# Eight-layer linear-attention transformer with feed-forward blocks and routed experts

A Trainium2 kernel in raw Bass, and a series of changes to it. Each change is traced through the code, then its result is given.

The kernel carries eight halves of 512 tokens through eight layers and then through eight experts. Each layer has four slots of two halves, and slot s overlaps attention for slot s with the feed-forward of slot s - 1 and the second norm of slot s - 2. PE does the products and transposes into eight PSUM banks, ACT does the exponentials, GELU and norm scaling, DVE does the sums, masks and moments, and Pool does the inverse deviations, residual rows and weight preparation, while SP loads weights. Every engine runs its own program, with layer 0 and the last layer unrolled around a `Fori` loop. Semaphores that rise once per tile order the engines, and `upto(l, s, h)` gives the count for a tile, with `base=8` where eight starting tiles were counted first.

## The inputs

The reference program's inputs, by name, type and shape:

~~~text
L0_attn_x: float32 [16, 256, 128]
L0_attn_Wq: float32 [8, 128, 128]
L0_attn_bq: float32 [8, 128]
L0_attn_Wk: float32 [8, 128, 128]
L0_attn_bk: float32 [8, 128]
L0_attn_Wv: float32 [8, 128, 128]
L0_attn_bv: float32 [8, 128]
L0_attn_Wo: float32 [8, 128, 128]
L0_attn_bo: float32 [8, 128]
L0_attn_g1: float32 [8, 128]
L0_attn_be1: float32 [8, 128]
L0_attn_g2: float32 [8, 128]
L0_attn_be2: float32 [8, 128]
L0_attn_W1: float32 [8, 128, 512]
L0_attn_c1: float32 [8, 512]
L0_attn_W2: float32 [8, 512, 128]
L0_attn_c2: float32 [8, 128]
L0_attn_gf: float32 [128]
L0_attn_bef: float32 [128]
L0_ffn_gamma: float32 [128]
L0_ffn_beta: float32 [128]
L0_ffn_router_w: float32 [8, 128]
L0_ffn_W1: float32 [8, 128, 512]
L0_ffn_W2: float32 [8, 512, 128]
~~~

## The kernel

This version passes the check below. Parts that the changes do not touch are left out, as marked.

~~~python
from contextlib import ExitStack
import numpy as np
import concourse.bass as bass
from concourse import mybir
F32 = mybir.dt.float32
F32R = mybir.dt.float32r
ALU = mybir.AluOpType
ACT = mybir.ActivationFunctionType
AX = mybir.AxisListType
P = 128
LAYERS = 8
EXPERTS = 8
HEADS, HEAD = 16, 8
FF = 4
HALVES = 8
T = 4
N = T * P
SLOTS = HALVES // 2
QKV = 3 * P
NORMS = 10
EPS = 1e-5
DEN_EPS = 1e-6
INV_TEMP = 1.0 / 1.5
KVW = P + HEADS
VW = P + 2
C_GIN, C_BIN = 0, 8
C_G1, C_B1 = 16, 24
C_BQ = 32
C_C1 = 40
C_GAMMA, C_BETA = 72, 73
C_END = 74
ROWS = 8
R_GIN, R_BIN, R_BO = 0, 1, 2
R_G1, R_B1, R_C2 = 3, 4, 5
R_BK = 6
def wait(eng, sem, count):
    if not isinstance(count, int) or count > 0:
        eng.wait_ge(sem, count)
def wait_apart(eng, sem, count, passed):
    wait(eng, sem, count)
    if not isinstance(count, int):
        eng.sem_inc(passed, 1)
def upto(l, s, h, per=1, base=0):
    return l * (HALVES * per) + per * (2 * s + h + 1 + base)
def build(nc, x, rows, cols, wqkv, wo, w1, w2, router, out):
    ctx = ExitStack()
    with ctx:
        def sb(name, shape, dt=F32):
            return ctx.enter_context(nc.sbuf_tensor(name, shape, dt))
        def sem(name):
            return ctx.enter_context(nc.semaphore(name))
        bank = [ctx.enter_context(nc.psum_tensor("ps01", [P, 2, 512], F32)),
                ctx.enter_context(nc.psum_tensor("ps23", [P, 2, 512], F32)),
                ctx.enter_context(nc.psum_tensor("ps45", [P, 2, 512], F32)),
                ctx.enter_context(nc.psum_tensor("ps67", [P, 2, 512], F32))]
        def ps(b):
            return bank[b // 2][:, b % 2, :]
# ... lines 58 to 158 left out
        LAST = LAYERS - 1
# ... lines 160 to 163 left out
        def _(sp):
            def load_raw(l):
                if not isinstance(l, int) or l > 0:
                    wait_apart(sp, qkv_scaled, l * 8, sp_passed)
                    wait_apart(sp, w1_scaled, l * 8, sp_passed)
                    wait_apart(sp, bias_mm, l * 8, sp_passed)
                sp.dma_start(raw_qkv[:, :], wqkv[bass.ds(l, 1)].rearrange("l p n -> (l p) n")).then_inc(raw_in, 16)
                sp.dma_start(raw_w1[:, :], w1[bass.ds(l, 1)].rearrange("l p n -> (l p) n")).then_inc(raw_in, 16)
            def set_qkv(l):
                wait_apart(sp, qkv_split, l * 8 + 8, sp_passed)
                wait_apart(sp, kvp_mm, upto(l, -1, 1), sp_passed)
                sp.dma_start(this_qkv[:, :, :].bitcast(F32), next_qkv[:, :, :].bitcast(F32)).then_inc(qkv_in, 16)
            def set_wo(l):
                wait_apart(sp, wo_mm, upto(l, -1, 1), sp_passed)
                sp.dma_start(this_wo[:, :], wo[bass.ds(l, 1)].rearrange("l p n -> (l p) n")).then_inc(wo_in, 16)
            def set_w1(l):
                wait_apart(sp, w1_split, l * 8 + 8, sp_passed)
                wait_apart(sp, w1_mm, upto(l, -1, 1, per=FF), sp_passed)
                sp.dma_start(this_w1[:, :, :].bitcast(F32), next_w1[:, :, :].bitcast(F32)).then_inc(w1_in, 16)
            def set_w2(l):
                wait_apart(sp, w2_mm, upto(l, -1, 1), sp_passed)
                sp.dma_start(this_w2[:, :, :],
                             w2[bass.ds(l, 1)].rearrange("l (c p) n -> (l p) c n", p=P)).then_inc(w2_in, 16)
            def load_rows(l):
                wait_apart(sp, rows_summed, l * 8, sp_passed)
                sp.dma_start(row[:, bass.ds(l, 1)].rearrange("p l r n -> p (l r n)"),
                             rows[bass.ds(l, 1)].rearrange("l n -> (l n)").partition_broadcast(P)).then_inc(row_in, 16)
# ... lines 191 to 213 left out
            for e in range(EXPERTS):
# ... lines 215 to 221 left out
                if e == 1:
                    wait(sp, w2_mm, upto(LAST, SLOTS - 1, 1))
                if e >= 2:
                    wait(sp, down_mm[e % 2], HALVES * (e // 2))
# ... lines 226 to 232 left out
        def _(pool):
# ... lines 234 to 241 left out
            pool.wait_ge(const_step, 7)
            g.affine_select(out=ident[:, :], in_=ident[:, :], compare_op=ALU.not_equal, fill=1.0, base=0,
                            pattern=[[-1, P]], channel_multiplier=1).then_inc(const_step, 1)
            same = mask[:, 0:P].rearrange("p (a b) -> p a b", b=HEAD)
            g.affine_select(out=same, in_=same, compare_op=ALU.is_ge, fill=0.0, base=0,
                            pattern=[[-HEAD, HEADS], [0, HEAD]], channel_multiplier=1).then_inc(const_step, 1)
            memb = mask[:, P:KVW]
            g.affine_select(out=memb, in_=memb, compare_op=ALU.is_ge, fill=0.0, base=0,
                            pattern=[[-HEAD, HEADS]], channel_multiplier=1).then_inc(const_step, 1)
            g.affine_select(out=tri[:, :, :], in_=tri[:, :, :], compare_op=ALU.is_gt, fill=0.0, base=0,
                            pattern=[[1, EXPERTS], [-1, EXPERTS]], channel_multiplier=0).then_inc(const_step, 1)
            pool.wait_ge(const_step, 11)
            g.affine_select(out=same, in_=same, compare_op=ALU.is_ge, fill=0.0, base=HEAD - 1,
                            pattern=[[HEAD, HEADS], [0, HEAD]], channel_multiplier=-1).then_inc(const_step, 1)
            g.affine_select(out=memb, in_=memb, compare_op=ALU.is_ge, fill=0.0, base=HEAD - 1,
                            pattern=[[HEAD, HEADS]], channel_multiplier=-1).then_inc(const_step, 1)
            pool.wait_ge(const_step, 13)
            g.memset(var[0][:, :], 0.0).then_inc(const_done, 1)
            def scale_qkv(l):
                wait_apart(pool, raw_in, l * 32 + 32, pool_passed)
# ... lines 262 to 271 left out
            def split_qkv(l):
                wait_apart(pool, qkv_scaled, l * 8 + 8, pool_passed)
                wait_apart(pool, qkv_in, l * 16, pool_passed)
                g.tensor_scalar(next_qkv[:, 0, :], scaled_qkv[:, :], 1.0, 0.0, ALU.mult, ALU.add).then_inc(qkv_split, 4)
                wait_apart(pool, qkv_split, l * 8 + 4, pool_passed)
                g.tensor_tensor(next_qkv[:, 1, :], scaled_qkv[:, :], next_qkv[:, 0, :].bitcast(F32),
                                ALU.subtract).then_inc(qkv_split, 4)
            def scale_w1(l):
                wait_apart(pool, raw_in, l * 32 + 32, pool_passed)
                wait_apart(pool, w1_split, l * 8, pool_passed)
                g.tensor_copy(gain1[:, :], col[:, bass.ds(l + C_G1, 1)]).then_inc(gain1_done, 8)
                wait_apart(pool, gain1_done, l * 8 + 8, pool_passed)
                g.tensor_scalar(scaled_w1[:, :], raw_w1[:, :], gain1[:, :], 0.0,
                                ALU.mult, ALU.add).then_inc(w1_scaled, 8)
            def hi_w1(l):
                wait_apart(pool, w1_scaled, l * 8 + 8, pool_passed)
                wait_apart(pool, w1_in, l * 16, pool_passed)
                g.tensor_scalar(next_w1[:, 0, :], scaled_w1[:, :], 1.0, 0.0, ALU.mult, ALU.add).then_inc(w1_split, 4)
            def lo_w1(l):
                wait_apart(pool, w1_split, l * 8 + 4, pool_passed)
                g.tensor_tensor(next_w1[:, 1, :], scaled_w1[:, :], next_w1[:, 0, :].bitcast(F32),
                                ALU.subtract).then_inc(w1_split, 4)
# ... lines 294 to 302 left out
            def inv_std1(l, s, h):
                inv_std(h, mv1_done, var1_done, pow1_done, rstd1_done, upto(l, s, h), x1_done, upto(l, s - 1, h))
            def inv_std2(l, s, h):
                inv_std(2 + h, mv2_done, var2_done, pow2_done, rstd2_done, upto(l, s, h, base=8),
                        x2_done, upto(l, s - 1, h, base=8))
            def rows_of(kind, l):
                return row[:, bass.ds(l, 1), kind, :].to_broadcast([P, T, P])
            def sum_rows(l):
                wait(pool, row_in, l * 16 + 16)
                for kind, other in ((R_BIN, R_BO), (R_B1, R_C2)):
                    r = row[:, bass.ds(l, 1), kind, :]
                    if not isinstance(l, int):
                        pool.sem_inc(pool_passed, 1)
                    g.tensor_tensor(r, r, row[:, bass.ds(l, 1), other, :], ALU.add).then_inc(rows_summed, 4)
            def resid_f(l, s, h, lw):
                wait_apart(pool, x1_done, upto(l, s, h), pool_passed)
                wait_apart(pool, s2_done, upto(l, s - 1, h), pool_passed)
                g.tensor_tensor(res_f[h][:, :, :], s1[h][:, :, :], rows_of(R_G1, lw), ALU.mult).then_inc(resf_mul, 1)
                wait_apart(pool, resf_mul, upto(l, s, h), pool_passed)
                g.tensor_tensor(res_f[h][:, :, :], res_f[h][:, :, :], rows_of(R_B1, lw), ALU.add).then_inc(resf_done, 1)
            def resid_a(l, s, h, lw):
                u = (2 * s + h) % HALVES
                wait_apart(pool, x2_done, upto(l, s, h, base=8), pool_passed)
                wait_apart(pool, s1_done, upto(l, s, h), pool_passed)
                g.tensor_tensor(res_a[:, u], s2[h][:, :, :], rows_of(R_GIN, lw), ALU.mult).then_inc(resa_mul, 1)
                wait_apart(pool, resa_mul, upto(l, s, h, base=8), pool_passed)
                g.tensor_tensor(res_a[:, u], res_a[:, u], rows_of(R_BIN, lw), ALU.add).then_inc(resa_done, 1)
            def prep_router():
                pool.wait_ge(router_in, 16)
                g.tensor_scalar(r_sc[:, :], r_raw[:, :], col[:, C_GAMMA:C_GAMMA + 1], 0.0, ALU.mult, ALU.add).then_inc(r_prep, 1)
                pool.wait_ge(r_prep, 1)
                g.tensor_scalar(r_hi[:, :], r_sc[:, :], 1.0, 0.0, ALU.mult, ALU.add).then_inc(r_prep, 1)
                pool.wait_ge(r_prep, 2)
                g.tensor_tensor(r_lo[:, :], r_sc[:, :], r_hi[:, :].bitcast(F32), ALU.subtract).then_inc(r_prep, 1)
                wait(pool, bias_mm, LAYERS * 8)
                wait(pool, boff_done, LAYERS * 8)
                g.tensor_scalar(boff[:, :], ones[:, :], col[:, C_BETA:C_BETA + 1], 0.0, ALU.mult, ALU.add).then_inc(r_prep, 1)
            def prep_expert(e, until_scaled=None):
                dst = w1_set[e % 2]
                if until_scaled is not False:
                    wait(pool, raw_in, 32 * LAYERS + 16 * (e + 1))
                    wait(pool, w1_split, LAYERS * 8)
# ... lines 345 to 352 left out
                elif e == 1:
                    wait(pool, w1_mm, upto(LAST, SLOTS - 1, 1, per=FF))
                else:
                    wait(pool, up_mm[e % 2], FF * HALVES * (e // 2))
# ... lines 357 to 360 left out
            def start(s):
                for h in two:
                    inv_std2(-1, s, h)
            def start_resid(s):
                for h in two:
                    resid_a(-1, s, h, 0)
            pool.wait_ge(col_in, 16)
            scale_qkv(0)
# ... lines 369 to 378 left out
            def slot(l, s, first, last):
                p1, p2 = not first or s >= 1, not first or s >= 2
                lw1 = l if s >= 1 else l - 1
                lw2 = l if s >= 2 else l - 1
                if p1:
                    inv_std1(l, s - 1, 0)
                    inv_std1(l, s - 1, 1)
                    resid_f(l, s - 1, 0, lw1)
                    resid_f(l, s - 1, 1, lw1)
                if s == 1:
                    if not last:
                        scale_qkv(l + 1)
                    else:
                        prep_router()
                elif s == 2:
                    if not last:
                        scale_w1(l + 1)
                    else:
                        prep_expert(0, until_scaled=True)
                elif s == 3 and not last:
                    lo_w1(l + 1)
                if p2:
                    inv_std2(l, s - 2, 0)
                    resid_a(l, s - 2, 0, lw2 + 1)
                    inv_std2(l, s - 2, 1)
                    resid_a(l, s - 2, 1, lw2 + 1)
                if s == 0:
                    sum_rows(l + 1)
                elif s == 1:
                    wait_apart(pool, rows_summed, l * 8 + 16, pool_passed)
                    if not last:
                        split_qkv(l + 1)
                elif s == 2:
                    if not last:
                        hi_w1(l + 1)
                    else:
                        prep_expert(0, until_scaled=False)
            for s in range(SLOTS):
                if s == 1:
                    start(2)
                    start(3)
# ... lines 420 to 422 left out
            with pool.Fori(1, LAST) as l:
                for s in range(SLOTS):
                    slot(l, s, False, False)
            for s in range(SLOTS):
                slot(LAST, s, False, True)
            def final_inv(k, u):
# ... lines 429 to 446 left out
            def start_output(u):
                pool.wait_ge(f_norm[1], u + 1)
                g.tensor_tensor(res_a[:, u], x_all[:, u], ek[u % 2][:, :, :], ALU.add).then_inc(acc_done, 1)
# ... lines 450 to 455 left out
            resid_f(LAST, 3, 1, LAST)
            resid_a(LAST, 2, 0, LAYERS)
            resid_a(LAST, 2, 1, LAYERS)
            final_inv(1, 0)
            stack_norm(1)
            inv_std2(LAST, 3, 0)
            resid_a(LAST, 3, 0, LAYERS)
            start_output(0)
            final_inv(2, 0)
# ... lines 465 to 467 left out
            inv_std2(LAST, 3, 1)
            resid_a(LAST, 3, 1, LAYERS)
            start_output(1)
            for u in range(HALVES):
# ... lines 472 to 484 left out
        def _(act):
            a = nc.scalar
            def load_table(func, column, loaded, count):
                wait(act, loaded, count)
                a.activation(warm[:, column:column + 1], ones[:, 0:1], func).then_inc(loaded, 1)
            def phi_q(l, s, h):
                if s == 0 and h == 0:
                    wait(act, bias_done, l * 8 + 8)
                wait(act, q_mm, upto(l, s, h))
                wait_apart(act, qt_done, upto(l, s - 1, h), act_passed)
                a.activation(eq[h][:, :], ps(3 * h), ACT.Relu, bias=bq_neg[:, bass.ds(l, 1)], scale=-1.0).then_inc(q_rel, 1)
                wait(act, q_rel, upto(l, s, h))
                a.activation(eq[h][:, :], eq[h][:, :], ACT.Exp, scale=-1.0).then_inc(q_exp, 1)
            def phi_k(l, s, h):
                wait(act, kt_done, upto(l, s, h))
                wait(act, k_done, upto(l, s - 1, h))
                a.activation(ek[h][:, :, :], kt[h][:, :, :], ACT.Relu, scale=-1.0).then_inc(k_rel, 1)
                wait(act, k_rel, upto(l, s, h))
                a.activation(ek[h][:, :, :], ek[h][:, :, :], ACT.Exp, scale=-1.0).then_inc(k_exp, 1)
            def split_x1(l, s, h):
                wait(act, t1_mm, upto(l, s, h))
                wait(act, w1_mm, upto(l, s - 1, h, per=FF))
                a.activation(x1_hi[h][:, :], ps(7 if h == 0 else 0), ACT.Copy).then_inc(x1_hi_done, 1)
            def gelu(l, s, h, lw):
                for c in range(FF):
                    if c == 0:
                        wait(act, w2_mm, upto(l, s - 1, h))
                    wait_apart(act, w1_mm, upto(l, s, h, per=FF) - (FF - 1 - c), act_passed)
                    a.activation(hid[h][:, c, :], ps(3 + h + c), ACT.Gelu,
                                 bias=col[:, bass.ds(lw * FF + (C_C1 + c), 1)]).then_inc(hid_done, 1)
            def copy_att(l, s, h):
                wait(act, attt_mm, upto(l, s, h))
                wait(act, wo_mm, upto(l, s - 1, h))
                a.activation(att_t[h][:, :], ps(2 * h), ACT.Copy).then_inc(attt_sb, 1)
            def split_xt(l, s, h):
                u = (2 * s + h) % HALVES
                wait(act, t2_mm, upto(l, s, h, base=8))
                wait(act, kvp_mm, upto(l, s, h))
                a.activation(xt_hi[:, u], ps(4 + h), ACT.Copy).then_inc(xt_hi_done, 1)
            def scale_rows(i, src, dst, tile_sem):
                for t in range(T):
                    ins = a.activation(dst[:, t, :], src[:, t, :], ACT.Identity, bias=shift[i][:, t:t + 1],
                                       scale=rstd[i][:, t:t + 1])
                ins.then_inc(tile_sem, 1)
            def norm1(l, s, h):
                wait(act, rstd1_done, upto(l, s, h))
                scale_rows(h, s1[h], s1[h], x1_done)
            def norm2(l, s, h):
                wait(act, rstd2_done, upto(l, s, h, base=8))
                scale_rows(2 + h, s2[h], s2[h], x2_done)
            def start(s):
                for h in two:
                    act.wait_ge(rstd2_done, 2 * s + h + 1)
                    wait(act, t2_mm, 2 * s + h - 1)
                    wait(act, resa_done, 2 * s + h - 1)
                    scale_rows(2 + h, x_all[:, 2 * s + h], s2[h], x2_done)
                    split_xt(-1, s, h)
            start(0)
            start(1)
            def slot(l, s, first, last):
                p1, p2 = not first or s >= 1, not first or s >= 2
                lw = l if s >= 1 else l - 1
                phi_q(l, s, 0)
                phi_k(l, s, 0)
                if p1:
                    norm1(l, s - 1, 0)
                phi_q(l, s, 1)
                if p1:
                    split_x1(l, s - 1, 0)
                    norm1(l, s - 1, 1)
                phi_k(l, s, 1)
                if p1:
                    split_x1(l, s - 1, 1)
                    load_table(ACT.Gelu, 0, gelu_table, l * SLOTS + (s - 1))
                    gelu(l, s - 1, 0, lw)
                if p2:
                    norm2(l, s - 2, 0)
                if p1:
                    gelu(l, s - 1, 1, lw)
                copy_att(l, s, 0)
                copy_att(l, s, 1)
                if p2:
                    norm2(l, s - 2, 1)
                if p2 and not (last and s >= 2):
                    split_xt(l, s - 2, 0)
                    split_xt(l, s - 2, 1)
                load_table(ACT.Exp, 1, exp_table, l * SLOTS + s)
            act.wait_ge(const_done, 1)
            for s in range(SLOTS):
                if s == 1:
                    start(2)
                    start(3)
                slot(0, s, True, False)
            with act.Fori(1, LAST) as l:
                for s in range(SLOTS):
                    slot(l, s, False, False)
            for s in range(SLOTS):
                slot(LAST, s, False, True)
            def sum_norm(u):
                act.wait_ge(f_rstd[1], u + 1)
                wait(act, f_mv[2], u - 1)
                wait(act, acc_done, u - 1)
                scale_rows(6 + u % 2, x_all[:, u], ek[u % 2], f_norm[1])
            def expert_norm(u):
                act.wait_ge(f_rstd[2], u + 1)
                act.wait_ge(f_norm[1], u + 1)
                wait(act, ft_mm, u - 1)
                scale_rows(8 + u % 2, ek[u % 2], att[u % 2], f_norm[2])
            def silu(r, k, u, buf):
                for c in range(FF):
                    wait_apart(act, up_mm[k], r * (FF * HALVES) + (FF * u + c + 1), act_passed)
                    a.activation(hid[buf][:, c, :], ps(c), ACT.Silu,
                                 bias=e_bias[:, bass.ds(r * 2 + k, 1), c]).then_inc(up_done[k], 1)
# ... lines 598 to 601 left out
            gelu(LAST, 3, 0, LAST)
            norm2(LAST, 2, 0)
            norm2(LAST, 2, 1)
            gelu(LAST, 3, 1, LAST)
            sum_norm(0)
            norm2(LAST, 3, 0)
            expert_norm(0)
            sum_norm(1)
            norm2(LAST, 3, 1)
            act.wait_ge(eb_done, 1)
            for u in range(HALVES):
                act.wait_ge(ft_mm, u + 1)
                if u == 0:
                    wait(act, kvp_mm, upto(LAST, SLOTS - 1, 1))
                a.activation(xt_hi[:, u], ps(6), ACT.Copy).then_inc(xn_hi, 1)
                if u == 0:
# ... lines 618 to 623 left out
                act.wait_ge(r_sub, u + 1)
                a.activation(ex[:, :, :], ex[:, :, :], ACT.Exp, scale=INV_TEMP).then_inc(r_ex, 1)
                if u + 1 < HALVES:
                    expert_norm(u + 1)
# ... lines 628 to 631 left out
            def silu_sweep(r, k):
                wait(act, eb_done, r * 2 + (k + 1))
                before = (lambda n: r * HALVES + (n - HALVES)) if k == 0 else (lambda n: r * HALVES + n)
                for u in range(HALVES):
                    if u == 0 and k == 0:
                        wait(act, down_mm[0], r * HALVES)
                    if u < 2:
# ... lines 639 to 646 left out
        def _(dve):
# ... lines 648 to 656 left out
            def keys_values(l, s, h):
                wait(dve, kvp_mm, upto(l, s, h))
                wait(dve, kvm_mm, upto(l, s - 1, h))
                for half in two:
                    b = (1, 4)[h] + half
                    src = ps(b).rearrange("p (t n) -> p t n", t=2)
                    bias = row[:, bass.ds(l, 1), R_BK:R_BK + 2, :]
                    ins = d.tensor_tensor(kt[h][:, 2 * half:2 * half + 2, :], src[:, :, 0:P],
                                          bias[:, 0, 0:1, :].to_broadcast([P, 2, P]), ALU.add)
                ins.then_inc(kt_done, 1)
                for half in two:
                    b = (1, 4)[h] + half
                    src = ps(b).rearrange("p (t n) -> p t n", t=2)
                    bias = row[:, bass.ds(l, 1), R_BK:R_BK + 2, :]
                    ins = d.tensor_tensor(v[h][:, 2 * half:2 * half + 2, 0:P], src[:, :, P:2 * P],
                                          bias[:, 0, 1:2, :].to_broadcast([P, 2, P]), ALU.add)
                ins.then_inc(v_done, 1)
            def queries(l, s, h):
                wait(dve, q_exp, upto(l, s, h))
                wait(dve, att_mm, upto(l, s - 1, h))
                d.scalar_tensor_tensor(out=qt[h][:, :], in0=ps(3 * h), scalar=bq_one[:, bass.ds(l, 1)],
                                       in1=eq[h][:, :], op0=ALU.add, op1=ALU.max).then_inc(qt_done, 1)
            def keys(l, s, h):
                wait(dve, k_exp, upto(l, s, h))
                d.scalar_tensor_tensor(out=kt[h][:, :, :], in0=kt[h][:, :, :], scalar=1.0,
                                       in1=ek[h][:, :, :], op0=ALU.add, op1=ALU.max).then_inc(k_done, 1)
            def mask_kv(l, s, h):
                wait(dve, kvm_mm, upto(l, s, h))
                wait(dve, att_mm, upto(l, s - 1, h))
                src = ps(1 + h).rearrange("p (q n) -> p q n", q=2)
                d.tensor_tensor(kv[h][:, :, 0:P], src[:, :, 0:P],
                                mask[:, 0:P].unsqueeze(1).to_broadcast([P, 2, P]), ALU.mult)
                for q in two:
                    ins = d.tensor_scalar(kv[h][:, q, P:KVW], mask[:, P:KVW], src[:, q, P:P + 1], None, ALU.mult)
                ins.then_inc(kv_done, 1)
            def attend(l, s, h):
                wait(dve, att_mm, upto(l, s, h))
                wait(dve, attt_mm, upto(l, s - 1, h))
                src = bank[h][:, :, 0:2 * KVW].rearrange("p b (t n) -> p b t n", t=2)
                d.tensor_scalar(den[h][:, :, :].rearrange("p (b t) c -> p b t c", b=2), src[:, :, :, P:KVW], DEN_EPS, None,
                                ALU.add).then_inc(den_done, 1)
                wait(dve, den_done, upto(l, s, h))
                d.reciprocal(rec[h][:, :, :], den[h][:, :, :]).then_inc(rec_done, 1)
                wait(dve, rec_done, upto(l, s, h))
                for b in two:
                    ins = d.tensor_tensor(
                        att[h][:, 2 * b:2 * b + 2, :].rearrange("p t (a c) -> p t a c", c=HEAD),
                        src[:, b, :, 0:P].rearrange("p t (a c) -> p t a c", c=HEAD),
                        rec[h][:, 2 * b:2 * b + 2, :].unsqueeze(3).to_broadcast([P, 2, HEADS, HEAD]), ALU.mult)
                ins.then_inc(att_done, 1)
            def add_res1(l, s, h):
                u = (2 * s + h) % HALVES
                wait(dve, wo_mm, upto(l, s, h))
                wait(dve, resa_done, upto(l, s, h))
                wait(dve, t1_mm, upto(l, s - 1, h))
                wait(dve, resf_done, upto(l, s - 1, h))
                d.tensor_tensor(s1[h][:, :, :], ps(7 - h).rearrange("p (t n) -> p t n", t=T), res_a[:, u],
                                ALU.add).then_inc(s1_done, 1)
            def moments1(l, s, h):
                wait(dve, s1_done, upto(l, s, h))
                wait(dve, rstd1_done, upto(l, s - 1, h))
                moments(h, s1[h], stat1_done, mv1_done, upto(l, s, h))
            def lo_x1(l, s, h):
                wait(dve, x1_hi_done, upto(l, s, h))
                wait(dve, w1_mm, upto(l, s - 1, h, per=FF))
                d.tensor_tensor(x1_lo[h][:, :], ps(7 if h == 0 else 0), x1_hi[h][:, :].bitcast(F32),
                                ALU.subtract).then_inc(x1_lo_done, 1)
            def add_res2(l, s, h, lastl=False):
                wait(dve, w2_mm, upto(l, s, h))
                wait(dve, resf_done, upto(l, s, h))
                if not (lastl and s >= 1):
                    wait(dve, t2_mm, upto(l, s - 1, h, base=8))
                wait(dve, resa_done, upto(l, s - 1, h, base=8))
                d.tensor_tensor(s2[h][:, :, :], ps(3 if h == 0 else 6).rearrange("p (t n) -> p t n", t=T),
                                res_f[h][:, :, :], ALU.add).then_inc(s2_done, 1)
            def moments2(l, s, h):
                wait(dve, s2_done, upto(l, s, h))
                wait(dve, rstd2_done, upto(l, s - 1, h, base=8))
                moments(2 + h, s2[h], stat2_done, mv2_done, upto(l, s, h, base=8))
            def lo_xt(l, s, h):
                u = (2 * s + h) % HALVES
                wait(dve, xt_hi_done, upto(l, s, h, base=8))
                d.tensor_tensor(xt_lo[:, u], ps(4 + h), xt_hi[:, u].bitcast(F32), ALU.subtract).then_inc(xt_lo_done, 1)
            def biases(l):
                wait(dve, bias_mm, l * 8 + 8)
                wait(dve, row_in, l * 16 + 16)
                b = ps(1)
                kvb = row[:, bass.ds(l, 1), R_BK:R_BK + 2, :].rearrange("p l a n -> p (l a) n")
# ... lines 745 to 752 left out
            def start(s):
                for h in two:
                    u = 2 * s + h
                    dve.wait_ge(x_in[u], 16)
                    wait(dve, rstd2_done, u - 1)
                    moments(2 + h, x_all[:, u], stat2_done, mv2_done, u + 1)
            def start_lo(s):
                for h in two:
                    lo_xt(-1, s, h)
# ... lines 762 to 764 left out
            start_lo(0)
            start_lo(1)
            def slot(l, s, first, last):
                p1, p2 = not first or s >= 1, not first or s >= 2
                if s == 0:
                    wait(dve, bias_done, l * 8 + 8)
                if p1:
                    moments1(l, s - 1, 0)
                keys_values(l, s, 0)
                if p1:
                    moments1(l, s - 1, 1)
                queries(l, s, 0)
                keys_values(l, s, 1)
                keys(l, s, 0)
                queries(l, s, 1)
                if p1:
                    lo_x1(l, s - 1, 0)
                if p2:
                    add_res2(l, s - 2, 1, last)
                mask_kv(l, s, 0)
                keys(l, s, 1)
                if p1:
                    lo_x1(l, s - 1, 1)
                if p2:
                    moments2(l, s - 2, 0)
                mask_kv(l, s, 1)
                attend(l, s, 0)
                attend(l, s, 1)
                if p2:
                    moments2(l, s - 2, 1)
                if p1:
                    add_res2(l, s - 1, 0, last)
                if p2 and not (last and s >= 2):
                    lo_xt(l, s - 2, 0)
                    lo_xt(l, s - 2, 1)
                if s == 2 and not last:
                    biases(l + 1)
                if s == 2 and last:
                    dve.wait_ge(eb_mm, 1)
                    d.tensor_copy(r_bias[:, :], ps(1)[:, 0:EXPERTS]).then_inc(rb_done, 1)
                    d.tensor_copy(e_bias[:, 0, :], ps(1)[:, 260:260 + FF]).then_inc(eb_done, 1)
                add_res1(l, s, 0)
                add_res1(l, s, 1)
            for s in range(SLOTS):
                if s == 1:
                    start(2)
                    start(3)
                    start_lo(2)
                    start_lo(3)
                slot(0, s, True, False)
            with dve.Fori(1, LAST) as l:
                for s in range(SLOTS):
                    slot(l, s, False, False)
            for s in range(SLOTS):
                slot(LAST, s, False, True)
            stats = [0]
            def final_moments(k, u, src):
                i = 4 + 2 * k + u % 2
# ... lines 823 to 831 left out
            def stack_moments(u):
                wait(dve, resa_done, upto(LAST, 0, u, base=8))
                final_moments(0, u, res_a[:, u])
            def outer_residual(u):
# ... lines 836 to 846 left out
            def expert_moments(u):
                dve.wait_ge(f_norm[1], u + 1)
                final_moments(2, u, ek[u % 2])
            steps = [0]
            def link(ins):
                steps[0] += 1
                ins.then_inc(r_step, 1)
                dve.wait_ge(r_step, steps[0])
# ... lines 855 to 928 left out
            def combine_sweep(r, k, last=False):
                for u in range(HALVES):
                    if u == 0:
                        wait(dve, comb[1 - k], r * HALVES + (HALVES if k == 1 else 0))
                    combine(r, k, u, 4 + u % 2)
                    if u == 3 and not last:
                        wait(dve, eb_mm, r * 2 + (k + 2))
                        d.tensor_copy(e_bias[:, bass.ds(r * 2 + (k + 1), 1), :],
# ... lines 937 to 943 left out
        def _(pe):
            t_ = nc.tensor
            def three(out_, a_hi, a_lo, b_hi, b_lo):
                t_.matmul(out_, a_hi, b_hi, start=True, stop=False)
                t_.matmul(out_, a_hi, b_lo, start=False, stop=False)
                return t_.matmul(out_, a_lo, b_hi, start=False, stop=True)
            def project(l, s, h, first, last):
                u = (2 * s + h) % HALVES
                if s == 0 and h == 0:
                    wait(pe, qkv_in, l * 16 + 16)
                wait(pe, xt_lo_done, upto(l, s, h))
                if h == 1:
                    wait(pe, s2_done, upto(l, s - 2, 0))
                three(ps(3 * h), this_qkv[:, 0, 0:P], this_qkv[:, 1, 0:P], xt_hi[:, u], xt_lo[:, u]).then_inc(q_mm, 1)
                if h == 1 and not (last and s == 3):
                    wait(pe, xt_lo_done, (4 if s == 0 else HALVES) if first and s < 3 else upto(l, s - 3, 1, base=8))
                elif h == 0 and ((s == 3 and not last) or (first and s == 0)):
                    wait(pe, bias_done, l * 8 + (16 if s == 3 else 8))
                elif h == 0 and s == 3:
                    wait(pe, eb_done, 1)
                for t in range(T):
# ... lines 965 to 987 left out
            def flip(b, src):
                for t in range(T):
                    ins = t_.transpose(ps(b)[:, t * P:(t + 1) * P], src[:, t, :], ident[:, :])
                return ins
            def flip_att(l, s, h):
                wait(pe, att_done, upto(l, s, h))
                flip(2 * h, att[h]).then_inc(attt_mm, 1)
            def out_proj(l, s, h):
                if s == 0 and h == 0:
                    wait(pe, wo_in, l * 16 + 16)
                wait(pe, attt_sb, upto(l, s, h))
                wait(pe, hid_done, upto(l, s - 1, 1, per=FF) - h)
                for t in range(T):
                    ins = t_.matmul(ps(7 - h)[:, t * P:(t + 1) * P], att_t[h][:, t * P:(t + 1) * P], this_wo[:, :],
                                    start=True, stop=True)
                ins.then_inc(wo_mm, 1)
            def flip_x1(l, s, h, tail=False):
                wait(pe, x1_done, upto(l, s, h))
                if h == 1 and not tail:
                    wait(pe, qt_done, upto(l, s + 1, 0))
                flip(7 if h == 0 else 0, s1[h]).then_inc(t1_mm, 1)
            def ff_up(l, s, h, lw, between=None):
                if s % SLOTS == 0 and h == 0:
                    wait(pe, w1_in, lw * 16 + 16)
                wait(pe, x1_lo_done, upto(l, s, h))
                if h == 0:
                    wait(pe, s2_done, upto(l, s - 1, 1))
                for c in range(FF):
                    chunk = slice(c * P, (c + 1) * P)
                    if h == 1 and c < 3:
                        wait(pe, hid_done, upto(l, s, 0, per=FF) - 2 + c)
                    three(ps(3 + h + c), this_w1[:, 0, chunk], this_w1[:, 1, chunk], x1_hi[h][:, :], x1_lo[h][:, :]
                          ).then_inc(w1_mm, 1)
                    if c == 1 and between is not None:
                        between()
            def ff_down(l, s, h, lw, between=None):
                if s % SLOTS == 0 and h == 0:
                    wait(pe, w2_in, lw * 16 + 16)
                wait(pe, hid_done, upto(l, s, h, per=FF))
                if h == 1:
                    wait(pe, s1_done, upto(l, s + 1, 1) if not (isinstance(l, int) and l == LAST and s == 3)
                         else upto(l, s, 1))
                for t in range(T):
                    for c in range(FF):
                        ins = t_.matmul(ps(3 if h == 0 else 6)[:, t * P:(t + 1) * P], hid[h][:, c, t * P:(t + 1) * P],
                                        this_w2[:, c, :], start=c == 0, stop=c == FF - 1)
                    if t == T - 2 and between is not None:
                        between()
                ins.then_inc(w2_mm, 1)
            def flip_x2(l, s, h):
                wait(pe, x2_done, upto(l, s, h, base=8))
                if isinstance(l, int) and l == -1:
                    wait(pe, xt_lo_done, upto(l, s - 1, h, base=8))
                    if s == 2:
                        pe.wait_ge(v_done, 2)
                else:
                    wait(pe, hid_done, upto(l, s + 1, 1, per=FF) - 3 + h)
                flip(4 + h, s2[h]).then_inc(t2_mm, 1)
            def bias_products(l):
                if isinstance(l, int) and l == 0:
                    pe.wait_ge(col_in, 16)
                wait(pe, raw_in, l * 32 + 32)
# ... lines 1050 to 1057 left out
            def router_bias():
                pe.wait_ge(r_prep, 4)
                t_.matmul(ps(1)[:, 0:EXPERTS], boff[:, :], r_raw[:, :], start=True, stop=True).then_inc(rb_mm, 1)
            def expert_bias(e, b, at):
                wait(pe, raw_in, 32 * LAYERS + (e * 16 + 16))
                for c in range(FF):
                    ins = t_.matmul(ps(b)[:, at + c:at + c + 1], raw_w1[:, c * P:(c + 1) * P],
                                    col[:, C_BETA:C_BETA + 1], start=True, stop=True)
                ins.then_inc(eb_mm, 1)
            pe.wait_ge(const_done, 1)
            def start(s):
                for h in two:
                    flip_x2(-1, s, h)
# ... lines 1071 to 1073 left out
            def slot(l, s, first, last):
                p1, p2 = not first or s >= 1, not first or s >= 2
                lw1 = l if s >= 1 else l - 1
                lw2 = l if s >= 2 else l - 1
                project(l, s, 0, first, last)
                project(l, s, 1, first, last)
                if p2:
                    ff_down(l, s - 2, 1, lw2, between=lambda: flip_x1(l, s - 1, 0))
                elif p1:
                    flip_x1(l, s - 1, 0)
                key_value(l, s, 0)
                if p1:
                    ff_up(l, s - 1, 0, lw1, between=lambda: flip_x1(l, s - 1, 1))
                key_value(l, s, 1)
                attention(l, s, 0, first)
                attention(l, s, 1, first)
                if p1:
                    ff_up(l, s - 1, 1, lw1)
                flip_att(l, s, 0)
                flip_att(l, s, 1)
                if p1:
                    ff_down(l, s - 1, 0, lw1)
                if p2 and not (last and s >= 2):
                    flip_x2(l, s - 2, 0)
                    flip_x2(l, s - 2, 1)
                if s == 2 and not last:
                    bias_products(l + 1)
                if s == 2 and last:
                    router_bias()
                    expert_bias(0, 1, 260)
                out_proj(l, s, 0)
                out_proj(l, s, 1)
            for s in range(SLOTS):
                if s == 1:
                    start(2)
                    start(3)
                slot(0, s, True, False)
            with pe.Fori(1, LAST) as l:
                for s in range(SLOTS):
                    slot(l, s, False, False)
            for s in range(SLOTS):
                slot(LAST, s, False, True)
            ff_down(LAST, 2, 1, LAST)
            flip_x1(LAST, 3, 0, tail=True)
            flip_x1(LAST, 3, 1, tail=True)
            ff_up(LAST, 3, 0, LAST)
            ff_up(LAST, 3, 1, LAST)
# ... lines 1121 to 1131 left out
            def up(r, k, u):
                w = w1_set[k]
                for c in range(FF):
                    chunk = slice(c * P, (c + 1) * P)
                    if isinstance(r, int) and r == 0:
                        wait(pe, up_done[1 - k], FF * (u - 1 + k) + c + 1)
                    elif u > 0:
# ... lines 1139 to 1151 left out
            for u in range(HALVES):
                pe.wait_ge(f_norm[2], u + 1)
                if u == 0:
                    pe.wait_ge(s2_done, upto(LAST, 3, 1))
                wait(pe, xn_lo, u)
                flip(6, att[u % 2]).then_inc(ft_mm, 1)
# ... lines 1158 to 1203 left out
def kernel(**inputs):
# ... lines 1205 to 1208 left out
    A = "L0_attn_"
    def halves(y):
        return np.ascontiguousarray(y.reshape(HALVES, T, P, P).transpose(0, 2, 1, 3))
# ... lines 1212 to 1230 left out
    args = [nc.dram_tensor(k, v.shape, mybir.dt.from_np(v.dtype), kind="ExternalInput").ap() for k, v in arrays.items()]
    out = nc.dram_tensor("out", (HALVES, P, T, P), F32, kind="ExternalOutput").ap()
# ... lines 1233 to 1237 left out
~~~

## The check

Each version is built for the chip and then run in the instruction-level simulator with its race detector on. The run must end, and the outputs must be finite and agree with the reference within bounds. A version can fail by a data race (a PSUM bank conflict among them), a semaphore race, a deadlock, NaN or inf, wrong values, a read of memory that it has not written, or a refusal by the build. The simulator fills memory that was never written with NaN and refuses most reads of bytes that still belong to an earlier tile.

## Change 1, to the kernel above

~~~diff
--- before.py
+++ after.py
@@ -568,12 +568,9 @@
                 if p2 and not (last and s >= 2):
                     split_xt(l, s - 2, 0)
                     split_xt(l, s - 2, 1)
-                load_table(ACT.Exp, 1, exp_table, l * SLOTS + s)
-            act.wait_ge(const_done, 1)
             for s in range(SLOTS):
-                if s == 1:
-                    start(2)
-                    start(3)
+                if 1 <= s <= 2:
+                    start(s + 1)
                 slot(0, s, True, False)
             with act.Fori(1, LAST) as l:
                 for s in range(SLOTS):
@@ -777,23 +774,19 @@
                 keys_values(l, s, 1)
                 keys(l, s, 0)
                 queries(l, s, 1)
+                keys(l, s, 1)
+                if p2:
+                    add_res2(l, s - 2, 1, last)
                 if p1:
                     lo_x1(l, s - 1, 0)
-                if p2:
-                    add_res2(l, s - 2, 1, last)
-                mask_kv(l, s, 0)
-                keys(l, s, 1)
-                if p1:
                     lo_x1(l, s - 1, 1)
                 if p2:
                     moments2(l, s - 2, 0)
+                    moments2(l, s - 2, 1)
+                mask_kv(l, s, 0)
                 mask_kv(l, s, 1)
                 attend(l, s, 0)
                 attend(l, s, 1)
-                if p2:
-                    moments2(l, s - 2, 1)
-                if p1:
-                    add_res2(l, s - 1, 0, last)
                 if p2 and not (last and s >= 2):
                     lo_xt(l, s - 2, 0)
                     lo_xt(l, s - 2, 1)
~~~

The change drops ACT's per-slot Exp table load and `const_done` wait, spreads ACT's `start(2)` and `start(3)` over slots 1 and 2, and reorders DVE's `slot`, taking out `add_res2(l, s - 1, 0, last)`. Two things are to be checked: whether every `s2_done` count that `moments2` awaits is still produced, and whether ACT issues `start(3)` before it needs results that PE and DVE issue behind their own `start(3)`.

`add_res2` increments `s2_done` once per half, and the edited DVE slot calls it only as `add_res2(l, s - 2, 1, last)`. In layer 0 `p2` is false in slots 0 and 1. So in slot 2 one `add_res2` stands ahead of `moments2(l, s - 2, 1)`, which waits for `upto(0, 0, 1)` = 2. DVE could not pass that line.

ACT stops sooner. Its loop runs `start(2)`, then slot 1, and leaves `start(3)` for the trip s = 2. In slot 1 `phi_q(l, s, 0)` waits for `q_mm` at `upto(0, 1, 0)` = 3, and slot 0 projected two halves. The third comes from PE's `project(l, s, 0, first, last)` in slot 1, which PE issues behind its own `start(3)`. There `flip_x2(-1, s, h)` with s = 3, h = 0 waits for `x2_done` at -8 + 15 = 7.

The seventh `x2_done` comes from ACT's `start(3)`, behind the slot in which ACT waits. ACT waits for PE and PE for ACT. DVE's `start_lo(3)` wants `xt_hi_done` 7 from the same `start(3)`, so DVE halts ahead of slot 1 and never meets the missing `add_res2`.

Verdict: it deadlocks.

Result: the version deadlocked.

~~~text
DeadlockException: Deadlock detected!
simulate(): machine quiescent with 27 timeline(s) still parked — deadlock:
  core 0 I-1706: parked on SemWait { wait: SyncWait { sync_type: semaphore, id: 133, ant_name: Some("q_mm"), wait_mode: sem_ge_imm, wait_value: Some(3), wait_reg: None }, receive_overhead_ns: 4 }
  core 0 I-348: parked on SemWait { wait: SyncWait { sync_type: semaphore, id: 169, ant_name: Some("x2_done"), wait_mode: sem_ge_imm, wait_value: Some(7), wait_reg: None }, receive_overhead_ns: 35 }
  core 0 I-350: parked on DeviceAcquire { device: Engine { engine: Pool, component: WAIT_STAGE }, role: OTHER, parts: DeviceParts { mask: 65535, mode: 0 } }
  core 0 I-352: parked on DeviceAcquire { device: Engine { engine: Pool, component: WAIT_STAGE }, role: OTHER, parts: DeviceParts { mask: 65535, mode: 0 } }
[cut]
~~~

## Change 2, to the kernel above

~~~diff
--- before.py
+++ after.py
@@ -321,10 +321,15 @@
                 wait_apart(pool, resf_mul, upto(l, s, h), pool_passed)
                 g.tensor_tensor(res_f[h][:, :, :], res_f[h][:, :, :], rows_of(R_B1, lw), ALU.add).then_inc(resf_done, 1)
             def resid_a(l, s, h, lw):
+                scale_resid(l, s, h, lw)
+                offset_resid(l, s, h, lw)
+            def scale_resid(l, s, h, lw):
                 u = (2 * s + h) % HALVES
                 wait_apart(pool, x2_done, upto(l, s, h, base=8), pool_passed)
                 wait_apart(pool, s1_done, upto(l, s, h), pool_passed)
                 g.tensor_tensor(res_a[:, u], s2[h][:, :, :], rows_of(R_GIN, lw), ALU.mult).then_inc(resa_mul, 1)
+            def offset_resid(l, s, h, lw):
+                u = (2 * s + h) % HALVES
                 wait_apart(pool, resa_mul, upto(l, s, h, base=8), pool_passed)
                 g.tensor_tensor(res_a[:, u], res_a[:, u], rows_of(R_BIN, lw), ALU.add).then_inc(resa_done, 1)
             def prep_router():
@@ -399,8 +404,9 @@
                     lo_w1(l + 1)
                 if p2:
                     inv_std2(l, s - 2, 0)
-                    resid_a(l, s - 2, 0, lw2 + 1)
+                    scale_resid(l, s - 2, 0, lw2 + 1)
                     inv_std2(l, s - 2, 1)
+                    offset_resid(l, s - 2, 0, lw2 + 1)
                     resid_a(l, s - 2, 1, lw2 + 1)
                 if s == 0:
                     sum_rows(l + 1)
@@ -709,7 +715,7 @@
                 wait(dve, wo_mm, upto(l, s, h))
                 wait(dve, resa_done, upto(l, s, h))
                 wait(dve, t1_mm, upto(l, s - 1, h))
-                wait(dve, resf_done, upto(l, s - 1, h))
+                wait(dve, resf_mul, upto(l, s - 1, h))
                 d.tensor_tensor(s1[h][:, :, :], ps(7 - h).rearrange("p (t n) -> p t n", t=T), res_a[:, u],
                                 ALU.add).then_inc(s1_done, 1)
             def moments1(l, s, h):
@@ -726,7 +732,7 @@
                 wait(dve, resf_done, upto(l, s, h))
                 if not (lastl and s >= 1):
                     wait(dve, t2_mm, upto(l, s - 1, h, base=8))
-                wait(dve, resa_done, upto(l, s - 1, h, base=8))
+                wait(dve, resa_mul, upto(l, s - 1, h, base=8))
                 d.tensor_tensor(s2[h][:, :, :], ps(3 if h == 0 else 6).rearrange("p (t n) -> p t n", t=T),
                                 res_f[h][:, :, :], ALU.add).then_inc(s2_done, 1)
             def moments2(l, s, h):
@@ -783,10 +789,10 @@
                     add_res2(l, s - 2, 1, last)
                 mask_kv(l, s, 0)
                 keys(l, s, 1)
+                if p2:
+                    moments2(l, s - 2, 0)
                 if p1:
                     lo_x1(l, s - 1, 1)
-                if p2:
-                    moments2(l, s - 2, 0)
                 mask_kv(l, s, 1)
                 attend(l, s, 0)
                 attend(l, s, 1)
@@ -794,6 +800,8 @@
                     moments2(l, s - 2, 1)
                 if p1:
                     add_res2(l, s - 1, 0, last)
+                add_res1(l, s, 0)
+                add_res1(l, s, 1)
                 if p2 and not (last and s >= 2):
                     lo_xt(l, s - 2, 0)
                     lo_xt(l, s - 2, 1)
@@ -803,8 +811,6 @@
                     dve.wait_ge(eb_mm, 1)
                     d.tensor_copy(r_bias[:, :], ps(1)[:, 0:EXPERTS]).then_inc(rb_done, 1)
                     d.tensor_copy(e_bias[:, 0, :], ps(1)[:, 260:260 + FF]).then_inc(eb_done, 1)
-                add_res1(l, s, 0)
-                add_res1(l, s, 1)
             for s in range(SLOTS):
                 if s == 1:
                     start(2)
@@ -1010,10 +1016,10 @@
                 if s % SLOTS == 0 and h == 0:
                     wait(pe, w1_in, lw * 16 + 16)
                 wait(pe, x1_lo_done, upto(l, s, h))
-                if h == 0:
-                    wait(pe, s2_done, upto(l, s - 1, 1))
                 for c in range(FF):
                     chunk = slice(c * P, (c + 1) * P)
+                    if h == 0 and c == 3:
+                        wait(pe, s2_done, upto(l, s - 1, 1))
                     if h == 1 and c < 3:
                         wait(pe, hid_done, upto(l, s, 0, per=FF) - 2 + c)
                     three(ps(3 + h + c), this_w1[:, 0, chunk], this_w1[:, 1, chunk], x1_hi[h][:, :], x1_lo[h][:, :]
@@ -1031,7 +1037,7 @@
                     for c in range(FF):
                         ins = t_.matmul(ps(3 if h == 0 else 6)[:, t * P:(t + 1) * P], hid[h][:, c, t * P:(t + 1) * P],
                                         this_w2[:, c, :], start=c == 0, stop=c == FF - 1)
-                    if t == T - 2 and between is not None:
+                    if t == 1 and between is not None:
                         between()
                 ins.then_inc(w2_mm, 1)
             def flip_x2(l, s, h):
@@ -1093,6 +1099,8 @@
                 flip_att(l, s, 1)
                 if p1:
                     ff_down(l, s - 1, 0, lw1)
+                out_proj(l, s, 0)
+                out_proj(l, s, 1)
                 if p2 and not (last and s >= 2):
                     flip_x2(l, s - 2, 0)
                     flip_x2(l, s - 2, 1)
@@ -1101,8 +1109,6 @@
                 if s == 2 and last:
                     router_bias()
                     expert_bias(0, 1, 260)
-                out_proj(l, s, 0)
-                out_proj(l, s, 1)
             for s in range(SLOTS):
                 if s == 1:
                     start(2)
~~~

The change splits `resid_a`, relaxes waits in `add_res1`, `add_res2` and `ff_up`, and moves `add_res1`, `out_proj`, `moments2` and the `between` call earlier. Two things are to be checked: whether `resf_mul` and `resa_mul` mark Pool's last reads of `s1` and `s2` before DVE overwrites them, and whether the banks of `ff_up`'s first three chunks for `h == 0` are free without the `s2_done` wait.

In `resid_f` the multiply reads `s1[h]` and increments `resf_mul`; the add touches `res_f[h]` and a row. `scale_resid` reads `s2[h]` and increments `resa_mul`; `offset_resid` touches `res_a[:, u]`. Each add waits for its own multiply before the next multiply is issued, so the counts follow the tiles. `t1_mm` and `t2_mm` still cover PE's reads.

For `h == 0` chunk c writes `ps(3 + c)`, and `add_res2` of half 1 reads `ps(6)`, the bank of chunk 3. Ahead of these chunks `queries(l, s, 1)` is the last reader of `ps(3)`, and `keys_values(l, s, 1)` of `ps(4)` and `ps(5)`. DVE issues both ahead of `lo_x1(l, s - 1, 0)`, whose `x1_lo_done` PE awaits. The Trainium skill's page "PSUM — Partial Sum Buffer" makes VectorE's queue strict FIFO, and `lo_x1` reads PSUM through the same single port.

`add_res1` now precedes `lo_xt`, but `out_proj` precedes `flip_x2` as well. It waits for `attt_sb` and `hid_done`, which ACT raises ahead of `split_xt`. `moments2` for half 0 needs counts of slot s - 1, and the `between` flip writes `ps(7)` while `ff_down` fills `ps(6)`.

Verdict: it passes the check.

Result: the version passed the check.

## Change 3, to the kernel above

~~~diff
--- before.py
+++ after.py
@@ -559,21 +559,17 @@
                     gelu(l, s - 1, 0, lw)
                 if p2:
                     norm2(l, s - 2, 0)
+                    norm2(l, s - 2, 1)
                 if p1:
                     gelu(l, s - 1, 1, lw)
                 copy_att(l, s, 0)
                 copy_att(l, s, 1)
-                if p2:
-                    norm2(l, s - 2, 1)
                 if p2 and not (last and s >= 2):
                     split_xt(l, s - 2, 0)
                     split_xt(l, s - 2, 1)
-                load_table(ACT.Exp, 1, exp_table, l * SLOTS + s)
-            act.wait_ge(const_done, 1)
             for s in range(SLOTS):
-                if s == 1:
-                    start(2)
-                    start(3)
+                if 1 <= s <= 2:
+                    start(s + 1)
                 slot(0, s, True, False)
             with act.Fori(1, LAST) as l:
                 for s in range(SLOTS):
@@ -777,13 +773,11 @@
                 keys_values(l, s, 1)
                 keys(l, s, 0)
                 queries(l, s, 1)
+                keys(l, s, 1)
+                if p2:
+                    add_res2(l, s - 2, 1, last)
                 if p1:
                     lo_x1(l, s - 1, 0)
-                if p2:
-                    add_res2(l, s - 2, 1, last)
-                mask_kv(l, s, 0)
-                keys(l, s, 1)
-                if p1:
                     lo_x1(l, s - 1, 1)
                 if p2:
                     moments2(l, s - 2, 0)
~~~

The change drops ACT's per-slot Exp table load and `const_done` wait, spreads its `start(2)` and `start(3)` over two slots, moves `norm2` for half 1 earlier, and rewrites DVE's middle sequence without `mask_kv(l, s, 0)`. Two things are to be checked: whether ACT issues `start(3)` before needing results PE and DVE issue behind theirs, and whether every `kv` half and `kv_done` count that attention uses is still produced.

PE issues `start(2)` and `start(3)` ahead of slot 1, while ACT now issues `start(3)` on the trip s = 2. In slot 1 ACT's `phi_q(l, s, 0)` waits for `q_mm` at `upto(0, 1, 0)` = 3, from a `project` behind PE's `start(3)`. That start flips tile (3, 0) and waits for `x2_done` at 7, which ACT's `start(3)` raises. This circle closes in slot 1.

Slot 0 holds a fault that is met before it. `mask_kv(l, s, h)` writes `kv[h]` and increments `kv_done`. The DVE slot keeps `mask_kv(l, s, 1)` alone, so `kv[0]` loses its write and `kv_done` gains one per slot in place of two. In slot 0 the remaining call waits for `kvm_mm` at 2 and skips `att_mm`, since `upto(0, -1, 1)` = 0. Its increment brings `kv_done` to 1, the very count `upto(0, 0, 0)` that stands for half 0.

PE issues `attention(l, s, 0, first)` of slot 0 ahead of `start(2)`. Half 1's increment passes for half 0's, and attention for half 0 reads `kv[0]` unwritten. `mask_kv` waits for the earlier tile's `att_mm` before it writes `kv[h]`, which marks attention as its reader, and no other printed line writes `kv[0]`.

Verdict: it reads memory that it has not written, or goes out of bounds.

Result: the version read memory that it had not written, or went out of bounds.

~~~text
RuntimeError: Attempt to read data for sbuf tensor kv0 (id: 44) accessed memory that's uninitialized
~~~

## Change 4, on top of change 2

~~~diff
--- before.py
+++ after.py
@@ -404,9 +404,8 @@
                     lo_w1(l + 1)
                 if p2:
                     inv_std2(l, s - 2, 0)
-                    scale_resid(l, s - 2, 0, lw2 + 1)
+                    resid_a(l, s - 2, 0, lw2 + 1)
                     inv_std2(l, s - 2, 1)
-                    offset_resid(l, s - 2, 0, lw2 + 1)
                     resid_a(l, s - 2, 1, lw2 + 1)
                 if s == 0:
                     sum_rows(l + 1)
@@ -715,7 +714,7 @@
                 wait(dve, wo_mm, upto(l, s, h))
                 wait(dve, resa_done, upto(l, s, h))
                 wait(dve, t1_mm, upto(l, s - 1, h))
-                wait(dve, resf_mul, upto(l, s - 1, h))
+                wait(dve, resf_done, upto(l, s - 1, h))
                 d.tensor_tensor(s1[h][:, :, :], ps(7 - h).rearrange("p (t n) -> p t n", t=T), res_a[:, u],
                                 ALU.add).then_inc(s1_done, 1)
             def moments1(l, s, h):
~~~

The change makes Pool's `slot` finish `resid_a` for half 0 before `inv_std2` for half 1 again, and returns `add_res1`'s wait from `resf_mul` to `resf_done`. Two things are to be checked: whether `resid_a` for half 0 can complete without anything that needs half 1's `rstd2_done`, and whether Pool reaches the `resf_done` count `add_res1` awaits without needing that `add_res1`.

In slot s `resid_a` for half 0 waits for `x2_done` from ACT's `norm2(l, s - 2, 0)`, which waits for `rstd2_done` at half 0's count, one below half 1's. ACT issues it behind `gelu(l, s - 1, 0, lw)`, fed by PE's `ff_up` of that tile. `ff_up` needs `x1_lo_done` and, at chunk 3, `s2_done` from `add_res2(l, s - 2, 1, last)`; these stand upstream of half 1's second norm. The `s1_done` wait names slot s - 2, and the add waits only for its own `resa_mul`. Pool therefore goes on to `inv_std2(l, s - 2, 1)`.

`resf_done` at `upto(l, s - 1, h)` comes from `resid_f(l, s - 1, h, lw1)`, issued by Pool ahead of both `inv_std2` calls. It waits for `x1_done`, whose input `s1[h]` was summed by `add_res1` of slot s - 1, and for `s2_done` at `upto(l, s - 2, h)`. Half 0 of that count was raised in slot s - 1. Half 1 comes from `add_res2(l, s - 2, 1, last)`, which DVE issues ahead of `add_res1(l, s, 0)`.

So the wait needs nothing from the `add_res1` behind it. Since the add follows `resf_mul`, it also covers the read of `s1[h]`.

Verdict: it passes the check.

Result: the version passed the check.

## Change 5, on top of change 2

~~~diff
--- before.py
+++ after.py
@@ -1016,10 +1016,10 @@
                 if s % SLOTS == 0 and h == 0:
                     wait(pe, w1_in, lw * 16 + 16)
                 wait(pe, x1_lo_done, upto(l, s, h))
+                if h == 0:
+                    wait(pe, s2_done, upto(l, s - 1, 1))
                 for c in range(FF):
                     chunk = slice(c * P, (c + 1) * P)
-                    if h == 0 and c == 3:
-                        wait(pe, s2_done, upto(l, s - 1, 1))
                     if h == 1 and c < 3:
                         wait(pe, hid_done, upto(l, s, 0, per=FF) - 2 + c)
                     three(ps(3 + h + c), this_w1[:, 0, chunk], this_w1[:, 1, chunk], x1_hi[h][:, :], x1_lo[h][:, :]
~~~

The change moves `ff_up`'s `s2_done` wait for `h == 0` from just before the fourth chunk back to before the first. Two things are to be checked: whether `add_res2` for the previous half 1 can raise `s2_done` without needing any of these chunks or the `flip_x1` issued between them, and whether `ps(6)` has been read by `add_res2` when the fourth chunk writes it.

In slot s PE runs `ff_up` for tile (s - 1, 0), so the wait is for `s2_done` at `upto(l, s - 2, 1)`, raised by `add_res2(l, s - 2, 1, last)`. That call needs `w2_mm` from `ff_down(l, s - 2, 1, lw2, ...)`, which PE issues first, and `resf_done`, `t2_mm` and `resa_mul` counts that belong to slot s - 1. Ahead of it on DVE are `queries(l, s, 1)`, fed by `project`, and `lo_x1(l, s - 1, 0)`, fed by the `flip_x1(l, s - 1, 0)` inside that same `ff_down`. The flip between the chunks is half 1's and serves `lo_x1(l, s - 1, 1)`, which DVE issues later. The count can rise while PE stands at the wait.

The fourth chunk writes `ps(3 + 0 + 3)` = `ps(6)`, which `add_res2` of half 1 reads before it increments `s2_done`. The wait precedes all four chunks, and the Trainium skill's page "TensorE: Matmul & The Clock Gate" has matmuls start in program order.

In slot 1 of layer 0 the count is `upto(0, -1, 1)` = 0 and is skipped. There `ps(6)` was read by `add_res1` in slot 0, ahead on DVE of the `lo_x1` that PE awaits.

Verdict: it passes the check.

Result: the version passed the check.

## Change 6, to the kernel above

~~~diff
--- before.py
+++ after.py
@@ -726,7 +726,7 @@
                 wait(dve, resf_done, upto(l, s, h))
                 if not (lastl and s >= 1):
                     wait(dve, t2_mm, upto(l, s - 1, h, base=8))
-                wait(dve, resa_done, upto(l, s - 1, h, base=8))
+                wait(dve, resa_mul, upto(l, s - 1, h, base=8))
                 d.tensor_tensor(s2[h][:, :, :], ps(3 if h == 0 else 6).rearrange("p (t n) -> p t n", t=T),
                                 res_f[h][:, :, :], ALU.add).then_inc(s2_done, 1)
             def moments2(l, s, h):
~~~

The change makes `add_res2` wait on `resa_mul` instead of `resa_done` before it overwrites `s2[h]`. Two things are to be checked: whether the multiply that increments `resa_mul` is the last Pool read of `s2[h]` for that tile, and whether `resa_mul` rises once per tile in tile order, the starting tiles included, so that `upto(l, s - 1, h, base=8)` names the right tile.

`resid_a` has two Pool instructions. The multiply reads `s2[h]`, writes `res_a[:, u]` and increments `resa_mul`; the add reads and writes `res_a[:, u]` and a row, and increments `resa_done`. The Trainium skill's page "GPSIMD Engine Reference" counts an instruction complete only when the reads and writes of all eight cores are done, so `resa_mul` covers all partitions of `s2[h]`. PE's read by `flip_x2` keeps its own `t2_mm` wait. `add_res2` does not touch `res_a`, and `add_res1`, which reads it, still waits for `resa_done`.

The add waits for `resa_mul` at `upto(l, s, h, base=8)` before Pool issues the next multiply. For a starting tile that is -8 + 2s + h + 9 = 2s + h + 1, so the eight starting tiles are numbered 1 to 8, and a tile of layer l has number 8l + 2s + h + 9. In the slot half 0 comes before half 1.

`add_res2(l, s, h)` waits for 8l + 2s + h + 7, two tiles earlier and so the same `s2[h]`. For tile (0, 0, 0) that is 7, starting tile (3, 0). The overwrite follows the read it must follow.

Verdict: it passes the check.

Result: the version passed the check.

## Change 7, on top of change 2

~~~diff
--- before.py
+++ after.py
@@ -732,7 +732,7 @@
                 wait(dve, resf_done, upto(l, s, h))
                 if not (lastl and s >= 1):
                     wait(dve, t2_mm, upto(l, s - 1, h, base=8))
-                wait(dve, resa_mul, upto(l, s - 1, h, base=8))
+                wait(dve, resa_done, upto(l, s - 1, h, base=8))
                 d.tensor_tensor(s2[h][:, :, :], ps(3 if h == 0 else 6).rearrange("p (t n) -> p t n", t=T),
                                 res_f[h][:, :, :], ALU.add).then_inc(s2_done, 1)
             def moments2(l, s, h):
@@ -789,10 +789,10 @@
                     add_res2(l, s - 2, 1, last)
                 mask_kv(l, s, 0)
                 keys(l, s, 1)
+                if p1:
+                    lo_x1(l, s - 1, 1)
                 if p2:
                     moments2(l, s - 2, 0)
-                if p1:
-                    lo_x1(l, s - 1, 1)
                 mask_kv(l, s, 1)
                 attend(l, s, 0)
                 attend(l, s, 1)
@@ -1099,8 +1099,6 @@
                 flip_att(l, s, 1)
                 if p1:
                     ff_down(l, s - 1, 0, lw1)
-                out_proj(l, s, 0)
-                out_proj(l, s, 1)
                 if p2 and not (last and s >= 2):
                     flip_x2(l, s - 2, 0)
                     flip_x2(l, s - 2, 1)
@@ -1109,6 +1107,8 @@
                 if s == 2 and last:
                     router_bias()
                     expert_bias(0, 1, 260)
+                out_proj(l, s, 0)
+                out_proj(l, s, 1)
             for s in range(SLOTS):
                 if s == 1:
                     start(2)
~~~

The change returns `add_res2`'s wait to `resa_done`, puts `lo_x1` for half 1 back before `moments2`, and moves PE's `out_proj` behind `flip_x2` and the bias products. Two things are to be checked: whether PE reaches `out_proj` without needing DVE work queued behind `add_res1`, and whether Pool reaches `offset_resid` behind `inv_std2` for half 1 without needing the `add_res2` that awaits its `resa_done`.

Behind `add_res1` on DVE stand `lo_xt`, `biases` and, in the last layer, the `r_bias` and `e_bias` copies. In a slot `flip_x2(l, s - 2, h)` waits for `x2_done` and for `hid_done`; its `xt_lo_done` wait is under `l == -1`. `x2_done` for half 1 goes back through `norm2` and `inv_std2` to `moments2(l, s - 2, 1)`, ahead of `add_res1` on DVE. `hid_done` comes from `gelu(l, s - 1, 1, lw)`. `bias_products` waits for `raw_in`, raised by SP's loads, and `biases` waits for its `bias_mm`, so the need runs the other way. `eb_mm` in `expert_bias` likewise feeds the copies.

`add_res2(l, s - 1, 0, last)` waits for `resa_done` at `upto(l, s - 2, 0, base=8)`, from `offset_resid` of that tile. The `inv_std2(l, s - 2, 1)` ahead of it takes `mv2_done` from `moments2(l, s - 2, 1)`, which DVE issues just ahead of that `add_res2`. These moments need `s2_done` from `add_res2(l, s - 2, 1, last)`, earlier in the slot, and `rstd2_done` of slot s - 1.

`lo_x1(l, s - 1, 1)` needs the flip after chunk 1 of `ff_up`, which uses nothing of `moments2(l, s - 2, 0)`.

Verdict: it passes the check.

Result: the version passed the check.
